# A change to a kernel

A Trainium2 kernel in raw Bass. Each change is traced through the code before it is run; then its result is given, and at the end why.

## The inputs

From the reference program:

~~~python
kernel_name = 'mk_prb_d1_jaxref_r4_7ad9c8'
~~~

The reference program's inputs, by name, type and shape:

~~~text
L0_attn_x: float32 [4, 1024, 256]
L0_attn_qkv_w: float32 [256, 768]
L0_attn_qkv_b: float32 [768]
L0_attn_rq_w: float32 [256, 64]
L0_attn_rq_b: float32 [64]
L0_attn_rkv_w: float32 [256, 128]
L0_attn_rkv_b: float32 [128]
L0_attn_rout_w: float32 [64, 256]
L0_attn_rout_b: float32 [256]
L0_attn_out_w: float32 [256, 256]
L0_attn_out_b: float32 [256]
L0_attn_gl_w: float32 [16, 1]
L0_attn_gr_w: float32 [16, 1]
L0_ffn_gate_w: float32 [64, 256]
L0_ffn_gate_bias: float32 [64]
L0_ffn_We_gate: float32 [64, 256, 128]
L0_ffn_We_up: float32 [64, 256, 128]
L0_ffn_We_down: float32 [64, 128, 256]
L0_ffn_Ws_gate: float32 [256, 128]
L0_ffn_Ws_up: float32 [256, 128]
L0_ffn_Ws_down: float32 [128, 256]
~~~

## The kernel

This version passes the check below. Parts that the changes do not touch are left out, as marked.

~~~python
from contextlib import ExitStack
import concourse.bass as bass
import concourse.mybir as mybir
from concourse.alu_op_type import AluOpType as ALU
ACT = mybir.ActivationFunctionType
AX_X = mybir.AxisListType.X
F32 = mybir.dt.float32
I32 = mybir.dt.int32
U32 = mybir.dt.uint32
BF16 = mybir.dt.bfloat16
P = 128
B, S, D = 4, 1024, 256
T = B * S
NB = T // P
BPS = S // P
DC = D // P
H, HD = 16, 16
HPC = P // HD
NPAIR = H // 2
LD, LH = 64, 4
LHD = LD // LH
VA = HD + 2
NLAT = 64
CH = S // NLAT
LPB = P // CH
PPC = NPAIR // DC
E, F, K = 64, 128, 8
G, TG = 8, 4
EPG = E // G
SCALE = 2.5
TILES = (T * K + E * (P - 1)) // P // 4 * 4 + 4
SLOTS = TILES * P
PAIRS = TILES // 2
PE_ROUND = 8
XS, YS = 4, 2
NX = 4
XN = 8
PER = NB // NX
HALF = NB // 2
MIX = 5
QT = -(-TILES // P)
RING = 8
WE = 3 * D
ROWS = 4
ROUND = 2.0 ** 23
MANY = 9
ZROWS = 4
FIRST_ROUND = 2
FILL = 3e38
EPS = 1e-5
NEG = -1e30
FLOOR = -1e20
TINY = 1e-30
def build(nc, A, out):
    with ExitStack() as ctx:
        def sb(name, shape, dt=F32):
            return ctx.enter_context(nc.sbuf_tensor(name, shape, dt))
        def ps(name, shape):
            return ctx.enter_context(nc.psum_tensor(name, shape, F32))
        def sem(name):
            return ctx.enter_context(nc.semaphore(name))
        x_all = sb("x_all", [P, NB, D])
        xT_all = sb("xT_all", [P, NB, DC, P])
        wqk = sb("wqk", [P, DC, 2 * D])
        wv = sb("wv", [P, DC, H, HD + 1])
        wrq = sb("wrq", [P, DC, 2 * LD])
        wrkv = sb("wrkv", [P, DC, 2 * LD])
        wout = sb("wout", [P, DC, D])
        wrout = sb("wrout", [P, D + H])
        wsg = sb("wsg", [P, DC, F])
        wsu = sb("wsu", [P, DC, F])
        wsd = sb("wsd", [F, D])
# ... lines 73 to 96 left out
        ra_t, rb_t, scores_t, sc_t = (table(n) for n in (0, 1, 3, 4))
        assert RING * WE <= 3 * NB * E
        ring_gu = shared_mem[:, 0:RING * 2 * D].rearrange("p (r c n) -> p r c n", r=RING, c=DC)
        ring_d = shared_mem[:, RING * 2 * D:RING * WE].rearrange("p (r n) -> p r n", r=RING)
        rows_in = shared_mem[:, 0:ROWS * K * D].rearrange("p (j k d) -> p j k d", j=ROWS, k=K)
        gbias = sb("gbias", [P, E])
        lower = sb("lower", [P, G, G])
        before = sb("before", [P, P], BF16)
# ... lines 105 to 120 left out
        ends_row = sb("ends_row", [1, E], I32)
        x_out_st = sb("x_out_st", [P, 2, D])
        idx_st = sb("idx_st", [P, ROWS, K], U32)
        xTs = sb("xTs", [P, DC, P])
        qz = sb("qz", [P, DC, HPC, P])
# ... lines 126 to 148 left out
        met = sb("met", [1, 4])
# ... lines 150 to 241 left out
        remote_ready = sem("remote_ready")
        remote_kept = sem("remote_kept")
        mix_steps = sem("mix_steps")
        z_ready = sem("z_ready")
        tz_ready = sem("tz_ready")
        local_kept = sem("local_kept")
        mixed_ready = sem("mixed_ready")
        mixed_turned = sem("mixed_turned")
        mixedT_ready = sem("mixedT_ready")
        out_ready = sem("out_ready")
        acc_done = sem("acc_done")
        stored = sem("stored")
        blocks_begun = sem("blocks_begun")
        cleared = sem("cleared")
        zeros_ready = sem("zeros_ready")
        route_steps = sem("route_steps")
        sel_ready = sem("sel_ready")
        ranks_ready = sem("ranks_ready")
        slots_ready = sem("slots_ready")
        tiles_ready = sem("tiles_ready")
        experts_known = sem("experts_known")
        words_ready = sem("words_ready")
        ranks_kept = sem("ranks_kept")
        scatter_in = [sem(f"scatter_in{j}") for j in range(2)]
        scattered = [sem(f"scattered{j}") for j in range(2)]
        weights_in = [sem(f"weights_in{j}") for j in range(2)]
        experts_ready = sem("experts_ready")
        pairs_done = sem("pairs_done")
        xs_in = [sem(f"xs_in{j}") for j in range(XS)]
        xs_turned = sem("xs_turned")
        xsT_ready = sem("xsT_ready")
        wt_ready = sem("wt_ready")
        gu_ready = sem("gu_ready")
        silu_ready = sem("silu_ready")
        h_ready = sem("h_ready")
        y_kept = sem("y_kept")
        y_out = [sem(f"y_out{j}") for j in range(YS)]
        idx_ready = sem("idx_ready")
        rows_ready = [sem(f"rows_ready{j}") for j in range(ROWS)]
        rows_landed = sem("rows_landed")
        weights_kept = sem("weights_kept")
        combine_steps = sem("combine_steps")
        combined = sem("combined")
        slot_rows = nc.dram_tensor("slot_rows", (SLOTS, D), F32, kind="Internal").ap()
        slot_outs = nc.dram_tensor("slot_outs", (SLOTS, D), F32, kind="Internal").ap()
        xn_tiles = nc.dram_tensor("xn_tiles", (NB, P, D), F32, kind="Internal").ap()
        slot_pairs = slot_rows.rearrange("(u a p) d -> u p a d", a=2, p=P)
        out_pairs = slot_outs.rearrange("(u a p) d -> u p a d", a=2, p=P)
        xt = A["L0_attn_x"].rearrange("b (t p) d -> p (b t) d", p=P)
        yt = out.rearrange("b (t p) d -> p (b t) d", p=P)
        rows = lambda w: w.rearrange("(c p) n -> p c n", p=P)
        col = lambda b, n: b.rearrange("(c p) -> p c", p=n)
        W_ALL = 16 * 20
        block = ctx.enter_context(nc.Block())
        @block.sync
        def _(sp):
            def load_x(n):
                t = slice(n * PER, (n + 1) * PER)
                sp.dma_start(x_all[:, t, :], xt[:, t, :]).then_inc(x_in[n], 16)
            load_x(0)
            sp.dma_start(gate_rows, A["L0_ffn_gate_w"]).then_inc(gate_in, 16)
            for n in range(1, NX):
                load_x(n)
            spread = lambda v: v.partition_broadcast(P)
            with nc.allow_non_contiguous_dma("biases, one value a partition"):
                sp.dma_start(gbias[:], spread(A["L0_ffn_gate_bias"])).then_inc(gate_in, 16)
                for dst, src in (
# ... lines 309 to 320 left out
                    (brq[0:LD, :], col(A["L0_attn_rq_b"], LD)),
                    (brq[LD:2 * LD, :], col(A["L0_attn_rq_b"], LD)),
                    (brk[:], col(A["L0_attn_rkv_b"], P)),
                    (brv[:], spread(A["L0_attn_rkv_b"][LD:2 * LD])),
                    (bout[:], spread(A["L0_attn_out_b"])),
                    (gl[:], spread(A["L0_attn_gl_w"].rearrange("d a -> (d a)"))),
                    (gr[:], spread(A["L0_attn_gr_w"].rearrange("d a -> (d a)"))),
                ):
                    sp.dma_start(dst, src).then_inc(w_in, 16)
                sp.wait_ge(wrout_cleared, 1)
                sp.dma_start(wrout[LD:LD + 1, 0:D], A["L0_attn_rout_b"].rearrange("(a d) -> a d", a=1)).then_inc(w_in, 16)
            for i in range(NB):
                sp.wait_ge(xn_staged, i + 1)
                sp.dma_start(xn_tiles[i], xn_st[:, i % XN, :]).then_inc(xn_out[i % XN], 16)
            clear = slot_rows.rearrange("(n p r) d -> n p (r d)", p=P, r=ZROWS)
            sp.wait_ge(zeros_ready, 1)
            with sp.Fori(0, SLOTS // (P * ZROWS)) as n:
                sp.dma_start(clear[n], zeros).then_inc(cleared, 16)
            sp.wait_ge(tiles_ready, 1)
            with nc.allow_non_contiguous_dma("a column to a row"):
                for q in range(QT):
                    sp.dma_start(expert_row[0:1, q * P:(q + 1) * P], tile_ei[:, q:q + 1]).then_inc(experts_known, 16)
            def stage_scatter(j, i, first):
                if not first:
                    sp.wait_ge(scattered[j], 16 * K * i)
                sp.dma_start(x_out_st[:, j, :], xn_tiles[2 * i + j]).then_inc(scatter_in[j], 16)
            sp.wait_ge(slots_ready, 1)
            for j in range(XN):
                sp.wait_ge(xn_out[j], 16 * (NB // XN))
            for j in range(2):
                stage_scatter(j, 0, True)
            with sp.Fori(1, NB // 2) as g:
                for j in range(2):
                    stage_scatter(j, g, False)
            for j in range(2):
                sp.wait_ge(scattered[j], 16 * K * NB // 2)
            sp.wait_ge(probs_turned, HALF * NPAIR)
            sp.wait_ge(masked, 2 * HALF * NPAIR)
            sp.wait_ge(probs, 2 * HALF * NPAIR)
            def load_pair(j, g, first):
                u = g * XS + j
                if not first:
                    sp.wait_ge(xs_turned, u - XS + 1)
                sp.dma_start(xs[:, j, :, :], slot_pairs[u]).then_inc(xs_in[j], 16)
            def store_pair(j, u):
                sp.wait_ge(y_kept, u + 1)
                sp.dma_start(out_pairs[u], ys[:, j % YS, :, :]).then_inc(y_out[j % YS], 16)
            for j in range(XS):
                load_pair(j, 0, True)
            with sp.Fori(1, PAIRS // XS) as g:
                for j in range(XS):
                    load_pair(j, g, False)
                    store_pair(j, (g - 1) * XS + j)
            for j in range(XS):
                store_pair(j, PAIRS - XS + j)
            for j in range(YS):
                sp.wait_ge(y_out[j], 16 * (PAIRS // YS))
            with sp.Fori(0, NB) as i:
                sp.wait_ge(combined, i + 1)
                sp.wait_ge(acc_done, i + 1)
                sp.dma_start(yt[:, i, :], x_all[:, i, :]).then_inc(stored, 16)
            sp.wait_ge(stored, 16 * NB)
        @block.gpsimd
        def _(pool):
            steps = 0
            def after(ins):
                nonlocal steps
                steps += 1
                ins.then_inc(pool_order, 1)
                pool.wait_ge(pool_order, steps)
            def fill(v, value, tests):
                for pattern, base, mult, op in tests:
                    after(nc.gpsimd.affine_select(out=v, in_=v, compare_op=op, fill=value, base=base,
                                                  pattern=pattern, channel_multiplier=mult))
# ... lines 395 to 398 left out
            after(nc.gpsimd.memset(eps[:], EPS))
            pool.sem_inc(ident_ready, 1)
            nc.gpsimd.memset(zeros, 0.0).then_inc(zeros_ready, 1)
            after(nc.gpsimd.memset(ones[:], 1.0))
# ... lines 403 to 430 left out
            pool.wait_ge(w_in, W_ALL)
            nc.gpsimd.tensor_scalar(brk[:], brk[:], float(CH), None, ALU.mult).then_inc(brk_ready, 1)
            def gate_column(dst, src, g, n):
                by_head = lambda x: x.rearrange("p (h d) -> p h d", d=HD)
                prod = by_head(gate_mul[:, 0:n * HD])
                after(nc.gpsimd.tensor_tensor(prod, by_head(src), g[:].unsqueeze(1).broadcast_to([P, n, HD]), ALU.mult))
                half = HD // 2
                while half > 1:
                    after(nc.gpsimd.tensor_tensor(prod[:, :, 0:half], prod[:, :, 0:half], prod[:, :, half:2 * half], ALU.add))
                    half //= 2
                after(nc.gpsimd.tensor_tensor(dst, prod[:, :, 0], prod[:, :, 1], ALU.add))
# ... lines 442 to 446 left out
            gate_column(wrout[:, D:D + H], wrout[:, 0:D], gr, H)
            pool.sem_inc(gate_cols, 1)
            with pool.Fori(0, NB // 2) as g:
                for j in range(2):
                    i = g * 2 + j
                    pool.wait_ge(xn_staged, i + 1)
                    pool.wait_ge(consts, 1)
                    nc.gpsimd.tensor_tensor(x_all[:, i, :], x_all[:, i, :], bout[:], ALU.add).then_inc(x_biased, 1)
            def stage_indices(j, t, n):
                pool.sem_inc(blocks_begun, 1)
                nc.gpsimd.tensor_copy(idx_st[:, j, :], slot_idx[:, t, :]).then_inc(idx_ready, 1)
            def load_expert(j, e, first):
                if not first:
                    end = pool.value_load(ends_row[0:1, bass.ds(e - RING, 1)], min_val=1, max_val=PAIRS + 1)
                    pool.wait_ge(pairs_done, end)
                r = e % RING
                pool.dma_start(ring_gu[:, r, :, 0:F], rows(A["L0_ffn_We_gate"][e])).then_inc(weights_in[j], 16)
                pool.dma_start(ring_gu[:, r, :, F:2 * F], rows(A["L0_ffn_We_up"][e])).then_inc(weights_in[j], 16)
                pool.dma_start(ring_d[:, r, :], A["L0_ffn_We_down"][e]).then_inc(weights_in[j], 16)
            def announce(j, g):
                pool.wait_ge(weights_in[j], 48 * (g + 1))
                pool.sem_inc(experts_ready, 1)
            def scatter(j, g, first=False, last=False):
                i = ROWS * g + j
                if not last:
                    if not first:
                        pool.wait_ge(scattered[(j + 1) % 2], 16 * K * ((ROWS // 2) * g + (j - 3) // 2 + 1))
                    stage_indices((j + 1) % ROWS, i + 1, i + 1)
                pool.wait_ge(scatter_in[j % 2], 16 * ((ROWS // 2) * g + j // 2 + 1))
                pool.wait_ge(idx_ready, i + 1)
                pool.sem_inc(blocks_begun, 1)
                for k in range(K):
                    pool.indirect_dma_start(slot_rows, bass.IndirectOffsetOnAxis(ap=idx_st[:, j, k:k + 1], axis=0),
                                            x_out_st[:, j % 2, :], None).then_inc(scattered[j % 2], 16)
            pool.wait_ge(slots_ready, 1)
            load_expert(0, 0, True)
            load_expert(1, 1, True)
            with pool.Fori(1, RING // 2) as g:
                for j in range(2):
                    announce(j, g - 1)
                    load_expert(j, 2 * g + j, True)
            pool.wait_ge(cleared, 16 * (SLOTS // (P * ZROWS)))
            pool.wait_ge(acc_done, FIRST_ROUND)
            stage_indices(0, 0, 0)
            for j in range(ROWS):
                scatter(j, 0, first=j < 3)
            with pool.Fori(1, NB // ROWS - 1) as g:
                for j in range(ROWS):
                    scatter(j, g)
            for j in range(ROWS):
                scatter(j, NB // ROWS - 1, last=j == ROWS - 1)
            with pool.Fori(RING // 2, E // 2) as g:
                for j in range(2):
                    announce(j, g - 1)
                    load_expert(j, 2 * g + j, False)
            for j in range(2):
                announce(j, E // 2 - 1)
            def announce_rows(j, g):
                pool.wait_ge(rows_ready[j], 16 * K * (g + 1))
                pool.sem_inc(rows_landed, 1)
            def gather(j, g, first=False, last=False):
                i = ROWS * g + j
                if not last:
                    if not first:
                        pool.wait_ge(rows_ready[(j + 1) % ROWS], 16 * K * (g + (j + 1) // ROWS))
                    stage_indices((j + 1) % ROWS, i + 1, NB + i + 1)
                if isinstance(g, int) and g == 0:
                    pool.wait_ge(idx_ready, NB + i + 1)
                    pool.sem_inc(blocks_begun, 1)
                else:
                    pool.wait_ge(combined, i - ROWS + 1)
                    pool.sem_inc(blocks_begun, 1)
                    pool.wait_ge(idx_ready, NB + i + 1)
                    pool.sem_inc(blocks_begun, 1)
                for k in range(K):
                    pool.indirect_dma_start(rows_in[:, j, k, :], None, slot_outs,
                                            bass.IndirectOffsetOnAxis(ap=idx_st[:, j, k:k + 1], axis=0)
                                            ).then_inc(rows_ready[j], 16)
                if not (isinstance(g, int) and i == 0):
                    announce_rows((j - 1) % ROWS, g + (j - 1) // ROWS)
            for j in range(2):
                pool.wait_ge(scattered[j], 16 * K * (NB // 2))
            for j in range(YS):
                pool.wait_ge(y_out[j], 16 * (PAIRS // YS))
            pool.wait_ge(weights_kept, 1)
            stage_indices(0, 0, NB)
            for j in range(ROWS):
                gather(j, 0, first=j < ROWS - 1)
            with pool.Fori(1, NB // ROWS - 1) as g:
                for j in range(ROWS):
                    gather(j, g)
            for j in range(ROWS):
                gather(j, NB // ROWS - 1, last=j == ROWS - 1)
            announce_rows(ROWS - 1, NB // ROWS - 1)
        @block.tensor
        def _(pe):
            mm = nc.tensor.matmul
            pe.wait_ge(gate_in, 32)
            pe.wait_ge(ident_ready, 1)
            for c in range(DC):
                last = nc.tensor.transpose(psM[:, c * E:(c + 1) * E], gate_rows[:, c * P:(c + 1) * P], ident[0:E, 0:E])
            last.then_inc(gw_turned, 1)
            pe.wait_ge(gw_ready, 1)
            def turn_x(m):
                pe.wait_ge(xn_staged, 2 * m + 2)
                if m >= 4:
                    pe.wait_ge(xT_kept, m - 3)
                for n in range(2):
                    for c in range(DC):
                        last = nc.tensor.transpose(turn_banks[m % 4][:, (n * DC + c) * P:(n * DC + c + 1) * P],
                                                   xn_st[:, (2 * m + n) % XN, c * P:(c + 1) * P], ident[:])
                last.then_inc(xn_turned, 1)
            def route(m):
                pe.wait_ge(xT_kept, m + 1)
                for i in (2 * m, 2 * m + 1):
                    for c in range(DC):
                        last = mm(logit_banks[i // PER][:, i % PER * E:(i % PER + 1) * E], xT_all[:, i, c, :], gateT[:, c, :],
                                  start=(c == 0), stop=(c == DC - 1))
                last.then_inc(logits, 1)
# ... lines 566 to 574 left out
            for n in range(4):
                mm((psS[:, n, :] if n < 2 else psT[:, n - 2, :]), before[:], sel_flat[:, n * 512:(n + 1) * 512], start=True, stop=True)
            for n, bank in enumerate((psQ, psV, psM, psO)):
                last = mm(bank[:], ones[:], sel_flat[:, n * 512:(n + 1) * 512], start=True, stop=True)
            last.then_inc(ranks_ready, 1)
            pe.wait_ge(ranks_kept, 1)
            pe.wait_ge(gate_cols, 1)
            def project_qk(i, nth):
                pe.wait_ge(xT_staged, i + 1)
                if nth:
                    pe.wait_ge(hs_ready, i)
                for m in range(2 * DC):
                    for c in range(DC):
                        last = mm(psQ[:, m * P:(m + 1) * P], wqk[:, c, m * P:(m + 1) * P], xTs[:, c, :],
                                  start=(c == 0), stop=(c == DC - 1))
                last.then_inc(qk_ready, 1)
            def project_v(i, nth):
                if nth > 1:
                    pe.wait_ge(acc_done, i - 1)
                if nth:
                    pe.wait_ge(v_kept, DC * i)
                    pe.wait_ge(rq_kept, i)
                for c in range(DC):
                    mm(psV[:, 0:D + H], xTs[:, c, :], wv[:, c].rearrange("p h d -> p (h d)"), start=(c == 0), stop=(c == DC - 1))
                for c in range(DC):
                    last = mm(psV[:, D + H:D + H + P], wrq[:, c, :], xTs[:, c, :], start=(c == 0), stop=(c == DC - 1))
                last.then_inc(v_ready, 1)
            def shared(i):
                pe.wait_ge(q_kept, DC * (i + 1))
                pe.wait_ge(k_kept, DC * (i + 1))
                for n, w in enumerate((wsg, wsu)):
                    for c in range(DC):
                        last = mm(psQ[:, n * P:(n + 1) * P], w[:, c, :], xTs[:, c, :], start=(c == 0), stop=(c == DC - 1))
                last.then_inc(sh_ready, 1)
            def turn_mixed(i, live):
                pe.wait_ge(mixed_ready, i + 1)
                if live:
                    pe.wait_ge(v_kept, DC * (i + 2))
                    pe.wait_ge(rq_kept, i + 2)
                else:
                    pe.wait_ge(acc_done, i)
                for c in range(DC):
                    last = nc.tensor.transpose(psV[:, c * P:(c + 1) * P],
                                               mixed[:].rearrange("p h d -> p (h d)")[:, c * P:(c + 1) * P], ident[:])
                last.then_inc(mixed_turned, 1)
            def out_project(i):
                pe.wait_ge(mixedT_ready, i + 1)
                pe.wait_ge(hs_kept, i + 1)
                for c in range(DC):
                    mm(psV[:, D:2 * D], mixedT[:, c, :], wout[:, c, :], start=(c == 0), stop=False)
                mm(psV[:, D:2 * D], hsT[:], wsd[:], start=False, stop=True).then_inc(out_ready, 1)
            def scores(i, p, nth):
                n = i * NPAIR + p
# ... lines 628 to 633 left out
                for par in range(2):
                    last = mm(psS[:, p % 2, par * 2 * P:(par + 1) * 2 * P], qz[:, c, (p % PPC) * 2 + par, :], kT[:, :, c, :],
                              start=True, stop=True)
                last.then_inc(s_ready, 1)
            def turn_probs(i, p, nth):
                n = i * NPAIR + p
                pe.wait_ge(probs, 2 * n + 2)
                if p >= 2 or nth:
                    pe.wait_ge(prT_ready, n - 1)
                for par in range(2):
                    for half in range(2):
                        last = nc.tensor.transpose(psT[:, p % 2, (2 * par + half) * P:(2 * par + half + 1) * P],
                                                   pr[:, p % 4, par, half * P:(half + 1) * P], ident[:])
                last.then_inc(probs_turned, 1)
# ... lines 648 to 659 left out
            def latent_kv(i, nth):
                pe.wait_ge(pooled, i + 1)
                if nth:
                    pe.wait_ge(remote_kept, i)
                for c in range(DC):
                    mm(psM[:, 0:NLAT], wrkv[:, c, :], pooledT[:, c, 0, :], start=(c == 0), stop=(c == DC - 1))
                for c in range(DC):
                    last = mm(psM[:, NLAT:NLAT + LD], pooledT[:, c, :, :].rearrange("p a n -> p (a n)"), wrkv[:, c, LD:2 * LD],
                              start=(c == 0), stop=(c == DC - 1))
                last.then_inc(lat_kv, 1)
            def latent_scores(i):
                pe.wait_ge(rk_kept, 3 * i + 3)
                pe.wait_ge(rq_kept, i + 1)
                mm(psM[:, 0:LH * NLAT], rqT[:], rkz[:].rearrange("p h n -> p (h n)"), start=True, stop=True).then_inc(lat_s, 1)
            def latent_turn(i):
                pe.wait_ge(lat_p, i + 1)
                flat = lpr[:].rearrange("p h n -> p (h n)")
                for n in range(2):
                    last = nc.tensor.transpose(psM[:, n * P:(n + 1) * P], flat[:, n * P:(n + 1) * P], ident[:])
                last.then_inc(lat_turned, 1)
            def latent_values(i):
                pe.wait_ge(lprT_ready, i + 1)
                for n in range(LH // 2):
                    last = mm(psM[:, 2 * n * (LHD + 1):2 * (n + 1) * (LHD + 1)], lprT[:, n, :],
                              rv[:, 2 * n:2 * n + 2, :].rearrange("p h d -> p (h d)"), start=True, stop=True)
                last.then_inc(lat_o, 1)
            def latent_out_turn(i):
                pe.wait_ge(lat_kept, i + 1)
                nc.tensor.transpose(psM[:, 0:P], lat[:], ident[:]).then_inc(lat_oT, 1)
            def latent_project(i):
                pe.wait_ge(latT_ready, i + 1)
                mm(psM[:, D - H:2 * D], latT[:], wrout[:], start=True, stop=True).then_inc(remote_ready, 1)
            def body(i, nth, live=True, tail=True, last_tail=True, ahead=True):
                for s in range(NPAIR):
                    if live:
# ... lines 695 to 725 left out
            def attention(start):
                nth = min(start, 2)
                project_qk(start, nth)
                body(start, nth, tail=False, last_tail=False)
                body(start + 1, max(nth, 1), last_tail=False)
                with pe.Fori(start + 2, start + HALF - 1) as i:
                    body(i, 2)
                body(start + HALF - 1, 2, ahead=False)
                body(start + HALF, 2, live=False)
                out_project(start + HALF - 1)
            def turn_tiles(j, u, turn, first):
                pe.wait_ge(xs_in[j], 16 * (turn + 1))
                if not first:
                    pe.wait_ge(xsT_ready, u - 1)
                for a in range(2):
                    for c in range(DC):
                        last = nc.tensor.transpose(psT[:, j % 2, (a * DC + c) * P:(a * DC + c + 1) * P],
                                                   xs[:, j, a, c * P:(c + 1) * P], ident[:])
                last.then_inc(xs_turned, 1)
            def experts_of(u):
                word = pe.value_load(pair_row[0:1, bass.ds(u, 1)], min_val=0, max_val=E * E - 1)
                return word % E, word // E
            def gate_up(j, u, first):
                if not first:
                    pe.wait_ge(h_ready, u - 1)
                pe.wait_ge(xsT_ready, u + 1)
                pe.wait_ge(wt_ready, u + 1)
                for a in range(2):
                    for n in range(2):
                        for c in range(DC):
                            last = mm(psS[:, j % 2, (2 * a + n) * P:(2 * a + n + 1) * P], wt[j % 2][:, a, c, n * F:(n + 1) * F],
                                      xsT[:, j % 2, a, c, :], start=(c == 0), stop=(c == DC - 1))
                last.then_inc(gu_ready, 1)
            def down(j, u, experts, first):
                pe.wait_ge(h_ready, u + 1)
                if not first:
                    pe.wait_ge(y_kept, u - 1)
                for a, e in enumerate(experts):
                    last = mm((psM, psO)[j % 2][:, a * D:(a + 1) * D], hT[:, j % 2, a, :], ring_d[:, e % RING, :],
                              start=True, stop=True)
                last.then_inc(pairs_done, 1)
            def round_of(g, first, final):
                u = g * PE_ROUND
                before = None if first else experts_of(u - 1)
                now = experts_of(u)
                for j in range(PE_ROUND):
                    more = not (final and j == PE_ROUND - 1)
                    if more:
                        turn_tiles((j + 1) % XS, u + j + 1, g * (PE_ROUND // XS) + (j + 1) // XS, first and j == 0)
                    if before:
                        down((j - 1) % XS, u + j - 1, before, first and j <= 2)
                    after = experts_of(u + j + 1) if more else None
                    if more:
                        gate_up((j + 1) % XS, u + j + 1, first and j == 0)
                    before, now = now, after
                return before
            def experts():
                turn_tiles(0, 0, 0, True)
                gate_up(0, 0, True)
                round_of(0, True, False)
                with pe.Fori(1, PAIRS // PE_ROUND - 1) as g:
                    round_of(g, False, False)
                last = round_of(PAIRS // PE_ROUND - 1, False, True)
                down(XS - 1, PAIRS - 1, last, False)
            attention(0)
            pe.wait_ge(words_ready, 1)
            pe.sem_inc(pairs_done, 1)
            experts()
            attention(HALF)
        @block.scalar
        def _(act):
            def keep_std(n):
                t = slice(n * PER, (n + 1) * PER)
                act.wait_ge(mv_done, 7 * (n + 1))
                nc.scalar.activation(std[:, t], var[:, t], ACT.Sqrt, bias=eps[:]).then_inc(std_done, 1)
            def keep_xT(m):
                act.wait_ge(xn_turned, m + 1)
                nc.scalar.copy(xT_all[:, 2 * m:2 * m + 2, :, :].rearrange("p n c t -> p (n c t)"), turn_banks[m % 4]).then_inc(xT_kept, 1)
            def keep_scores(n):
                act.wait_ge(logits, PER // 2 * (n + 1))
                nc.scalar.activation(scores_t[:, n * PER:(n + 1) * PER, :].rearrange("p t e -> p (t e)"), logit_banks[n],
                                     ACT.Sigmoid).then_inc(score_ready, 1)
# ... lines 808 to 821 left out
            def keep_k(i, c, nth):
                act.wait_ge(qk_ready, i + 1)
                if c > 0:
                    act.wait_ge(q_kept, DC * (i + 1))
                if nth:
                    act.wait_ge(s_ready, NPAIR * (i - 1) + PPC * (c + 1))
                act.wait_ge(consts, 1)
                nc.scalar.activation(kT[:, bass.ds(i % 2, 1), c, :].rearrange("p a t -> p (a t)"), psQ[:, (DC + c) * P:(DC + c + 1) * P], ACT.Identity,
                                     bias=bqk[:, DC + c:DC + c + 1]).then_inc(k_kept, 1)
            def keep_oa(i, nth):
                act.wait_ge(pv_pair, NPAIR * (i + 1))
                if nth:
                    act.wait_ge(mix_steps, MIX * i)
                nc.scalar.copy(oa[:].rearrange("p h d -> p (h d)"), psO[:, 0:H * VA]).then_inc(o_kept, 1)
            def keep_remote(i, nth):
                act.wait_ge(remote_ready, i + 1)
                if nth:
                    act.wait_ge(mixed_ready, i)
                nc.scalar.copy(remote_z[:], psM[:, D - H:2 * D]).then_inc(remote_kept, 1)
            def gate_tanh(i):
                act.wait_ge(z_ready, i + 1)
                nc.scalar.activation(tz[:], z[:], ACT.Tanh, scale=0.5).then_inc(tz_ready, 1)
            def keep_mixedT(i, nth):
                act.wait_ge(mixed_turned, i + 1)
                if nth:
                    act.wait_ge(out_ready, i)
                nc.scalar.copy(mixedT[:].rearrange("p c t -> p (c t)"), psV[:, 0:D]).then_inc(mixedT_ready, 1)
            def shared_tanh(i, nth):
                act.wait_ge(sh_ready, i + 1)
                if nth:
                    act.wait_ge(hs_ready, i)
                nc.scalar.activation(tg[:], psQ[:, 0:P], ACT.Tanh, scale=0.5).then_inc(tg_ready, 1)
            act.wait_ge(ranks_kept, 1)
            def exps(i, p, nth):
                n = i * NPAIR + p
                if p >= 4 or nth:
                    act.wait_ge(probs_turned, n - 3)
                for par in range(2):
                    act.wait_ge(masked, 2 * n + par + 1)
                    nc.scalar.activation(pr[:, p % 4, par, :], sm[:, p % 4, par, :], ACT.Exp,
                                         bias=nmax[:, p % 4, par:par + 1], scale=-1.0).then_inc(probs, 1)
            def keep_prT(i, p, nth):
                n = i * NPAIR + p
                act.wait_ge(probs_turned, n + 1)
                if p >= 2 or nth:
                    act.wait_ge(pv_pair, n - 1)
                nc.scalar.copy(prT[:, p % 2].rearrange("p a b t -> p (a b t)"), psT[:, p % 2, :]).then_inc(prT_ready, 1)
            def latent_exp(i, nth):
                act.wait_ge(lat_neg, i + 1)
                if nth:
                    act.wait_ge(lat_turned, i)
                nc.scalar.activation(lpr[:], lneg[:], ACT.Exp, scale=-1.0).then_inc(lat_p, 1)
            def keep_lprT(i):
                act.wait_ge(lat_turned, i + 1)
                nc.scalar.copy(lprT[:].rearrange("p a t -> p (a t)"), psM[:, 0:2 * P]).then_inc(lprT_ready, 1)
            def keep_latT(i):
                act.wait_ge(lat_oT, i + 1)
                nc.scalar.copy(latT[:], psM[:, 0:P]).then_inc(latT_ready, 1)
            def keep_hs(i, nth):
                act.wait_ge(hs_ready, i + 1)
                if nth:
                    act.wait_ge(out_ready, i)
                nc.scalar.copy(hsT[:], hs[:]).then_inc(hs_kept, 1)
            def body(i, nth, live=True, tail=True, ahead=True):
                for s in range(NPAIR):
                    if s == 0 and live:
# ... lines 888 to 913 left out
            def attention(start):
                nth = min(start, 2)
                keep_k(start, 0, nth)
                body(start, nth, tail=False)
                body(start + 1, max(nth, 1))
                with act.Fori(start + 2, start + HALF - 1) as i:
                    body(i, 2)
                body(start + HALF - 1, 2, ahead=False)
                body(start + HALF, 2, live=False)
            def keep_tiles(j, u, first):
                act.wait_ge(xs_turned, u + 1)
                if not first:
                    act.wait_ge(gu_ready, u - 1)
                nc.scalar.copy(xsT[:, j % 2].rearrange("p a c t -> p (a c t)"), psT[:, j % 2, :]).then_inc(xsT_ready, 1)
            def silu(j, u, first):
                act.wait_ge(gu_ready, u + 1)
                if not first:
                    act.wait_ge(h_ready, u - 1)
                nc.scalar.activation(sgT[:, j % 2, :, :], psS[:, j % 2, :].rearrange("p (a n) -> p a n", a=2)[:, :, 0:P],
                                     ACT.Silu).then_inc(silu_ready, 1)
            def keep_weights(j, u, first):
                if not first:
                    act.wait_ge(gu_ready, u - 1)
                for a in range(2):
                    e = act.value_load(expert_row[0:1, bass.ds(2 * u + a, 1)], min_val=0, max_val=E - 1)
                    act.wait_ge(experts_ready, e + 1)
                    last = nc.scalar.copy(wt[j % 2][:, a, :, :], ring_gu[:, e % RING, :, :])
                last.then_inc(wt_ready, 1)
            def step(j, g, nth, final):
                u = g * XS + j
                if not final:
                    keep_weights((j + 1) % XS, u + 1, nth == 0)
                silu(j, u, nth < 2)
                if not final:
                    keep_tiles((j + 1) % XS, u + 1, nth == 0)
            def experts():
                act.wait_ge(experts_known, 16 * QT)
                keep_weights(0, 0, True)
                keep_tiles(0, 0, True)
                for j in range(XS):
                    step(j, 0, j, False)
                with act.Fori(1, PAIRS // XS - 1) as g:
                    for j in range(XS):
                        step(j, g, MANY, False)
                for j in range(XS):
                    step(j, PAIRS // XS - 1, MANY, j == XS - 1)
# ... lines 960 to 968 left out
        def _(dve):
            v = nc.vector
            def measure(n):
# ... lines 972 to 979 left out
                dve.wait_ge(mv_done, 7 * n + 3)
                v.tensor_scalar(mean[:, t], mean[:, t], 0.5, None, ALU.mult).then_inc(mv_done, 1)
                v.tensor_tensor(mdif[:, t], mdif[:, t], mdif[:, t], ALU.mult).then_inc(mv_done, 1)
                v.tensor_scalar(var[:, t], var[:, t], 1.0 / D, None, ALU.mult).then_inc(mv_done, 1)
                dve.wait_ge(mv_done, 7 * n + 6)
                v.scalar_tensor_tensor(var[:, t], mdif[:, t], 0.25, var[:, t], ALU.mult, ALU.add).then_inc(mv_done, 1)
            def normalise(n):
                t = slice(n * PER, (n + 1) * PER)
                dve.wait_ge(std_done, n + 1)
                v.reciprocal(rstd[:, t], std[:, t]).then_inc(rstd_done, 1)
                dve.wait_ge(rstd_done, n + 1)
                for i in range(n * PER, (n + 1) * PER):
                    if i >= XN:
                        dve.wait_ge(xn_turned, (i - XN) // 2 + 1)
                        dve.wait_ge(xn_out[i % XN], 16 * (i // XN))
                    v.tensor_scalar(xn_st[:, i % XN, :], x_all[:, i, :], mean[:, i:i + 1], rstd[:, i:i + 1],
                                    ALU.subtract, ALU.mult).then_inc(xn_staged, 1)
            def keep_biased(n):
                dve.wait_ge(score_ready, n + 1)
                t = slice(n * PER, (n + 1) * PER)
                v.tensor_tensor(sc_t[:, t, :], scores_t[:, t, :], gbias[:].unsqueeze(1).broadcast_to([P, PER, E]),
                                ALU.add).then_inc(scores_kept, 1)
# ... lines 1002 to 1016 left out
            def bcast(ap, n, at):
                return ap.unsqueeze(at).broadcast_to([*ap.shape[:at], n, *ap.shape[at:]])
            n_route = 0
            def then(ins):
                nonlocal n_route
                n_route += 1
                ins.then_inc(route_steps, 1)
                dve.wait_ge(route_steps, n_route)
# ... lines 1025 to 1099 left out
            then(v.tensor_reduce(tile_e[:], tile_cmp[:], AX_X, ALU.add))
            ts(tile_ei[:], tile_e[:], float(E - 1), None, ALU.min).then_inc(tiles_ready, 1)
            then(tt(sc_t, sc_t, upto, ALU.add))
            then(tt(sc_t, sc_t, bcast(base, NB, 1), ALU.add))
# ... lines 1104 to 1106 left out
            then(last)
            ts(slot_idx[:], slot8[:], 1.0, None, ALU.subtract).then_inc(slots_ready, 1)
            def slot_weights(t, n, places):
                for k in places:
                    v.scalar_tensor_tensor(small[:, n * 2 + k // 4, (k % 4) * E:(k % 4 + 1) * E], sc_t[:, t, :], slot8[:, t, k:k + 1],
                                           scores_t[:, t, :], ALU.is_equal, ALU.mult, accum_out=w8[:, t, k:k + 1])
            def stage(i, nth):
                if nth:
                    dve.wait_ge(sh_ready, i)
                v.tensor_copy(xTs[:], xT_all[:, i, :, :]).then_inc(xT_staged, 1)
            def pool_chunks(i, blk, nth):
                if nth:
                    dve.wait_ge(lat_kv, i)
                dve.wait_ge(xT_staged, i + 1)
                src = xTs[:].rearrange("p c (n t) -> p c n t", t=CH)
                v.tensor_reduce(pooledT[:, :, 0, bass.ds(blk * LPB, LPB)], src, AX_X, ALU.add).then_inc(pool_sums, 1)
                dve.wait_ge(pool_sums, i + 1)
                v.tensor_copy(pooledT[:, :, 1, :], pooledT[:, :, 0, :]).then_inc(pooled, 1)
            def stage_mask(i, blk, nth):
                which = (blk + BPS - 1) // BPS + blk % 2
                if not isinstance(which, int):
                    which = dve.snap(which)
                if nth:
                    dve.wait_ge(masked, 2 * NPAIR * i)
                v.tensor_copy(mask[:], masks[:, bass.ds(which, 1), :].rearrange("p a t -> p (a t)")).then_inc(masks_staged, 1)
                dve.wait_ge(masks_staged, i + 1)
            def mix_step(ins, i, n):
                ins.then_inc(mix_steps, 1)
                return i * MIX + n
# ... lines 1136 to 1147 left out
            def mix(i):
                dve.wait_ge(tz_ready, i + 1)
                dve.wait_ge(mix_steps, i * MIX + 5)
                v.scalar_tensor_tensor(dif[:], bcast(tz[:], HD, 2), 1.0, dif[:], ALU.add, ALU.mult).then_inc(gdif_ready, 1)
                dve.wait_ge(gdif_ready, i + 1)
                v.scalar_tensor_tensor(mixed[:], dif[:], 0.5, remote, ALU.mult, ALU.add).then_inc(mixed_ready, 1)
            def keep_q(i, c, nth):
                if c == 0:
                    dve.wait_ge(k_kept, DC * i + 1)
                if nth:
                    dve.wait_ge(s_ready, NPAIR * (i - 1) + PPC * (c + 1))
                v.scalar_tensor_tensor(qz[:, c, :, :], bcast(psQ[:, c * P:(c + 1) * P], HPC, 1), bqk[:, c:c + 1],
                                       bcast(own_head[:], P, 2), ALU.add, ALU.mult).then_inc(q_kept, 1)
            def keep_v(i, c, nth):
                dve.wait_ge(v_ready, i + 1)
                if nth:
                    dve.wait_ge(pv_pair, NPAIR * (i - 1) + PPC * (c + 1))
                heads = slice(c * HPC, (c + 1) * HPC)
                v.tensor_tensor(va[:, bass.ds(i % 2, 1), heads, 0:HD + 1].rearrange("p a h d -> p (a h) d"), psV[:, 0:D + H].rearrange("p (h d) -> p h d", h=H)[:, heads, :],
                                bv[:, heads, :], ALU.add).then_inc(v_kept, 1)
            def keep_rq(i, nth):
                if nth:
                    dve.wait_ge(lat_s, i)
                v.tensor_scalar(rqT[:], psV[:, D + H:D + H + P], brq[:], None, ALU.add).then_inc(rq_kept, 1)
            def keep_rkv(i):
                dve.wait_ge(lat_kv, i + 1)
                v.scalar_tensor_tensor(rkz[:], bcast(psM[:, 0:NLAT], LH, 1), brk[:], bcast(rk_head[:], NLAT, 2),
                                       ALU.add, ALU.mult).then_inc(rk_kept, 1)
                for par in range(2):
                    r = slice(par * NLAT, (par + 1) * NLAT)
                    v.scalar_tensor_tensor(rv[r, par::2, 0:LHD],
                                           psM[r, NLAT:NLAT + LD].rearrange("p (h d) -> p h d", h=LH)[:, par::2, :], 1.0 / CH,
                                           brv[r, :].rearrange("p (h d) -> p h d", h=LH)[:, par::2, :],
                                           ALU.mult, ALU.add).then_inc(rk_kept, 1)
            def latent_max(i, blk):
                seen = blk * -LPB + (BPS - 1) * LPB
                if not isinstance(seen, int):
                    seen = dve.snap(seen)
                dve.wait_ge(lat_s, i + 1)
                v.tensor_tensor(lsm[:], psM[:, 0:LH * NLAT].rearrange("p (h n) -> p h n", h=LH), bcast(lat_wide[:, bass.ds(seen, NLAT)], LH, 1),
                                ALU.add).then_inc(lat_steps, 1)
                dve.wait_ge(lat_steps, 4 * i + 1)
                v.tensor_reduce(lmax[:], lsm[:], AX_X, ALU.max).then_inc(lat_steps, 1)
                dve.wait_ge(lat_steps, 4 * i + 2)
                v.scalar_tensor_tensor(lneg[:], bcast(lmax[:], NLAT, 2), FLOOR, lsm[:], ALU.max, ALU.subtract).then_inc(lat_neg, 1)
            def latent_out(i):
                dve.wait_ge(lat_o, i + 1)
                lo = psM[:, 0:LH * (LHD + 1)].rearrange("p (h d) -> p h d", h=LH)
                v.tensor_scalar(lden[:], lo[:, :, LHD], TINY, None, ALU.max).then_inc(lat_steps, 1)
                dve.wait_ge(lat_steps, 4 * i + 3)
                v.reciprocal(lrec[:], lden[:]).then_inc(lat_steps, 1)
                dve.wait_ge(lat_steps, 4 * i + 4)
                v.tensor_tensor(lat[:, 0:LD].rearrange("p (h d) -> p h d", h=LH), lo[:, :, 0:LHD], bcast(lrec[:], LHD, 2),
                                ALU.mult).then_inc(lat_kept, 1)
            def keep_shared(i, nth):
                dve.wait_ge(tg_ready, i + 1)
                v.scalar_tensor_tensor(sg[:], tg[:], 1.0, psQ[:, 0:P], ALU.add, ALU.mult).then_inc(sh_steps, 1)
                dve.wait_ge(sh_steps, i + 1)
                if nth:
                    dve.wait_ge(hs_kept, i)
                v.scalar_tensor_tensor(hs[:], sg[:], 0.5, psQ[:, P:2 * P], ALU.mult, ALU.mult).then_inc(hs_ready, 1)
            def accumulate(i):
                dve.wait_ge(out_ready, i + 1)
                v.tensor_tensor(x_all[:, i, :], psV[:, D:2 * D], x_all[:, i, :], ALU.add).then_inc(acc_done, 1)
            def mask_pair(i, p, nth):
                n = i * NPAIR + p
                dve.wait_ge(s_ready, n + 1)
                if p >= 4 or nth:
                    dve.wait_ge(probs, 2 * (n - 3))
                v.memset(met[:, p % 4:p % 4 + 1], 0.0)
                for par in range(2):
                    v.tensor_tensor_reduce(sm[:, p % 4, par, :], psS[:, p % 2, par * 2 * P:(par + 1) * 2 * P],
                                           mask[:], -1.0, -FLOOR, ALU.add, ALU.min,
                                           nmax[:, p % 4, par:par + 1]).then_inc(masked, 1)
            def body(i, blk, nth, live=True, tail=True, ahead=True, last_tail=True, next_blk=None, combining=False):
                if live:
                    stage_mask(i, blk, nth)
# ... lines 1225 to 1254 left out
            def combine(t, j, terms):
                for k in terms:
                    if k == 0:
                        dve.wait_ge(rows_landed, t + 1)
                    else:
                        dve.wait_ge(combine_steps, (K - 1) * t + k)
                    row = rows_in[:, bass.ds(j, 1), k, :].rearrange("p a d -> p (a d)")
                    ins = v.scalar_tensor_tensor(x_all[:, t, :], row, w8[:, t, k:k + 1], x_all[:, t, :], ALU.mult, ALU.add)
                    ins.then_inc(combine_steps if k < K - 1 else combined, 1)
# ... lines 1264 to 1282 left out
            def make_h(j, u, first):
                dve.wait_ge(silu_ready, u + 1)
                if not first:
                    dve.wait_ge(pairs_done, u)
                v.tensor_tensor(hT[:, j % 2, :, :], psS[:, j % 2, :].rearrange("p (a n) -> p a n", a=2)[:, :, P:2 * P],
                                sgT[:, j % 2, :, :], ALU.mult).then_inc(h_ready, 1)
            def keep_y(j, u, turn, first):
                dve.wait_ge(pairs_done, u + 2)
                if not first:
                    dve.wait_ge(y_out[j % YS], 16 * turn)
                v.tensor_copy(ys[:, j % YS, :, :].rearrange("p a d -> p (a d)"), (psM, psO)[j % 2][:]).then_inc(y_kept, 1)
            def step(j, g, nth):
                u = g * XS + j
                make_h(j, u, nth < 2)
                if nth > 0:
                    keep_y((j - 1) % XS, u - 1, 2 * g + (j + 1) // YS - 1, nth <= 2)
# ... lines 1299 to 1324 left out
_INS = ['L0_attn_x', 'L0_attn_qkv_w', 'L0_attn_qkv_b', 'L0_attn_rq_w', 'L0_attn_rq_b', 'L0_attn_rkv_w', 'L0_attn_rkv_b',
# ... lines 1326 to 1328 left out
def kernel(**inputs):
# ... lines 1330 to 1334 left out
    for name in _INS:
        arrays[f"in_{name}"] = np.ascontiguousarray(inputs[name])
        aps[name] = nc.dram_tensor(f"in_{name}", arrays[f"in_{name}"].shape, F32, kind="ExternalInput").ap()
    out = nc.dram_tensor("out", (B, S, D), F32, kind="ExternalOutput").ap()
# ... lines 1339 to 1342 left out
~~~

## The check

Each version is built for the chip and then run in the instruction-level simulator with its race detector on. The run must end, and the outputs must be finite and agree with the reference within bounds. A version can fail by a data race, a semaphore race, a deadlock, NaN or inf, wrong values, a read of memory that it has not written, or a refusal by the build. The simulator fills memory that was never written with NaN and refuses most reads of bytes that still belong to an earlier tile.

## Change 1, to the kernel above

~~~diff
--- before.py
+++ after.py
@@ -45,7 +45,7 @@
 ROUND = 2.0 ** 23
 MANY = 9
 ZROWS = 4
-FIRST_ROUND = 2
+IN_FLIGHT = 2
 FILL = 3e38
 EPS = 1e-5
 NEG = -1e30
@@ -476,25 +476,29 @@
                 pool.wait_ge(idx_ready, i + 1)
                 pool.sem_inc(blocks_begun, 1)
                 for k in range(K):
+                    if k >= IN_FLIGHT:
+                        pool.wait_ge(scattered[j % 2], 16 * (K * ((ROWS // 2) * g + j // 2) + k - IN_FLIGHT + 1))
+                        pool.sem_inc(blocks_begun, 1)
+                    elif not (isinstance(g, int) and i == 0):
+                        pool.wait_ge(scattered[(j - 1) % 2], 16 * (K * ((ROWS // 2) * g + (j - 1) // 2 + 1) + k - IN_FLIGHT + 1))
+                        pool.sem_inc(blocks_begun, 1)
                     pool.indirect_dma_start(slot_rows, bass.IndirectOffsetOnAxis(ap=idx_st[:, j, k:k + 1], axis=0),
                                             x_out_st[:, j % 2, :], None).then_inc(scattered[j % 2], 16)
             pool.wait_ge(slots_ready, 1)
-            load_expert(0, 0, True)
-            load_expert(1, 1, True)
-            with pool.Fori(1, RING // 2) as g:
-                for j in range(2):
-                    announce(j, g - 1)
-                    load_expert(j, 2 * g + j, True)
             pool.wait_ge(cleared, 16 * (SLOTS // (P * ZROWS)))
-            pool.wait_ge(acc_done, FIRST_ROUND)
             stage_indices(0, 0, 0)
             for j in range(ROWS):
                 scatter(j, 0, first=j < 3)
+                for e in range(j * RING // ROWS, (j + 1) * RING // ROWS):
+                    load_expert(e % 2, e, True)
             with pool.Fori(1, NB // ROWS - 1) as g:
                 for j in range(ROWS):
                     scatter(j, g)
             for j in range(ROWS):
                 scatter(j, NB // ROWS - 1, last=j == ROWS - 1)
+            for j in range(2):
+                pool.wait_ge(weights_in[j], 48 * (RING // 2))
+            pool.sem_inc(experts_ready, RING - 2)
             with pool.Fori(RING // 2, E // 2) as g:
                 for j in range(2):
                     announce(j, g - 1)
@@ -519,6 +523,12 @@
                     pool.wait_ge(idx_ready, NB + i + 1)
                     pool.sem_inc(blocks_begun, 1)
                 for k in range(K):
+                    if k >= IN_FLIGHT:
+                        pool.wait_ge(rows_ready[j], 16 * (K * g + k - IN_FLIGHT + 1))
+                        pool.sem_inc(blocks_begun, 1)
+                    elif not (isinstance(g, int) and i == 0):
+                        pool.wait_ge(rows_ready[(j - 1) % ROWS], 16 * (K * (g + (j - 1) // ROWS + 1) + k - IN_FLIGHT + 1))
+                        pool.sem_inc(blocks_begun, 1)
                     pool.indirect_dma_start(rows_in[:, j, k, :], None, slot_outs,
                                             bass.IndirectOffsetOnAxis(ap=idx_st[:, j, k:k + 1], axis=0)
                                             ).then_inc(rows_ready[j], 16)
~~~

### Trace

1. Hunks in order.
 - Constant: `FIRST_ROUND = 2` goes and `IN_FLIGHT = 2` comes.
 - `scatter`: before each indirect DMA there is a new wait, either on `scattered[j % 2]` (k >= 2) or on `scattered[(j - 1) % 2]` (k < 2, not block 0). Each is followed by an increment of `blocks_begun`.
 - Expert ring: the opening loads and the `Fori(1, RING // 2)` go, and so does the `acc_done` wait. Loads 0..7 now follow scatters 0..3, two each.
 - After the scatters: waits on `weights_in[0]` and `weights_in[1]`, then `experts_ready` rises by RING - 2.
 - `gather`: the same pair of waits on `rows_ready[j]` and `rows_ready[(j - 1) % ROWS]`.

2. Name check. The only printed use of `FIRST_ROUND` was `pool.wait_ge(acc_done, FIRST_ROUND)`, which is removed. `IN_FLIGHT` is a module constant that the closures read. This closes for the printed lines.

3. Does removing the `acc_done` wait expose memory? The scatter reads `idx_st`, filled from `slot_idx`, which `slots_ready` guards. It reads `x_out_st`, guarded by `scatter_in`, and writes `slot_rows`, guarded by `cleared`, which reaches 16 * (SLOTS // 512). None of these is written by the first two attention blocks in the printed lines. The `x_all` accumulation is not touched by a scatter, which reads `xn_tiles` copies. The wait paced the work; no printed buffer relied on it.

4. Are the moved ring loads still safe? `ring_gu` and `ring_d` occupy `shared_mem[:, 0:RING * WE]` = 8 * 768 = 6144 elements, and 3 * NB * E = 3 * 32 * 64 = 6144. The live tables 3 and 4, `scores_t` and `sc_t`, are presumably above that (`table` is left out). `pool.wait_ge(slots_ready, 1)` still precedes every load, and the loads are only later than before. For e = 0..7, `range(j * 8 // 4, (j + 1) * 8 // 4)` gives 0,1 / 2,3 / 4,5 / 6,7, so each ring slot is filled once.

5. Weight counts. Each parity gets four experts of three DMAs: 4 * 48 = 192, and the wait is 48 * (8 // 2) = 192. That is the full total, so no subset can satisfy it. `experts_ready` then rises by 6. The later loop starts at g = 4 with `announce(0, 3)`, also 192, making 7, and `announce(1, 3)` makes 8. The old code had announced 6 by the same point. Later `announce(j, g - 1)` waits cover everything issued on that semaphore, since `load_expert(j, ...)` comes after. This part holds.

6. Can the new arrangement hang? ScalarE's `keep_weights` waits for `experts_ready`, now raised only after all scatters. The scatters depend on `scatter_in`, which sync raises after `scattered[j]` reaches 128 * i; sync is not waiting for experts there. The pair loads need scatters finished in any case. No cycle appears.

7. Reachability of the scatter thresholds. Block 0 (g = 0, j = 0): k = 0,1 issue freely; k = 2 waits for `scattered[0]` >= 16 * (0 + 1) = 16; k = 7 waits for 96. Block 1: k = 0 waits for `scattered[0]` >= 16 * (8 - 1) = 112, k = 1 for 128. Block g = 3, j = 0: `(j - 1) // 2` = -1, so `scattered[1]` >= 16 * (8 * 6 - 1) = 752 and then 768; six odd blocks contribute 6 * 128 = 768. Last block (g = 7, j = 3), k = 7: 16 * (8 * 15 + 6) = 2016 of 2048. All are reachable, so there is no deadlock.

8. What can satisfy the threshold of 16 in block 0? Two DMAs are outstanding, k = 0 and k = 1, and both execute `.then_inc(scattered[j % 2], 16)` on the same semaphore. The wait wants the first to have finished. The Trainium skill's DMA page states that each of 16 engines posts its own +1, and that when two DMAs in flight share one semaphore, an intermediate threshold can be filled by the later one's early completions. With 9 from k = 0 and 7 from k = 1 the wait passes with neither complete. Even taken as whole increments of 16, k = 1's could be the one that meets it.

9. Does queue order on GpSimd rescue that? Both go through the same issuing engine, but that page says DMAs on one queue are not ordered in completion and that nothing orders them across the 16 engines. No wait lies between k = 0 and k = 1 of block 0. From k = 3 on the same holds: threshold 32 with k = 0, 1, 2 issued (48) can be met by several combinations. Hence these waits can be met by different increments.

10. Do the older waits have this form? `scattered` was waited for at 128 * n with no later block of that parity issued, since `scatter_in` for the next block follows sync's wait at 128 * i. `xs_in`, `xn_out` and `y_out` each have one DMA between waits, and `weights_in` covers all three. Those thresholds equal everything issued; the new ones do not. The new form is a different discipline.

11. Is memory harmed by the early pass? Within a block all eight scatters read the same stable `x_out_st` and write distinct slots. Reuse of `idx_st` and `x_out_st` stays behind full 128 * n counts. So the data would be right; the defect is in the semaphore alone.

12. Gather. Block 0: k = 2 waits for `rows_ready[0]` >= 16 with two outstanding, the same pattern. Block 1, k = 0 waits for `rows_ready[0]` >= 112 with 128 issued; k = 1 waits for 128, which is full. For g = 4, j = 0: `rows_ready[3]` >= 16 * (32 - 1) = 496 of 512. The last block (g = 7, j = 3), k = 7, waits for 16 * (56 + 6) = 992 of 1024. All reachable, and ambiguous in the same way. Actual reads of `rows_in` stay behind `announce_rows`, at the full 128 * (g + 1).

13. Weighing. Data, space, ring counts and progress all close. The outstanding fault is the partial threshold at k = 2 of the first scatter, which two unordered DMA completions can meet; it recurs through scatters and gathers. The remaining doubt is whether the detector treats completions from one GpSimd queue as ordered. The forecast is a semaphore race reported on `scattered[0]` in the first scatter block.

Verdict before the run: it fails with a semaphore race (chance of passing: 27 in 100).

### Result

The version failed with a semaphore race.

~~~text
SemaphoreRace: Pool (I-498) waits for semaphore $193 scattered0 >= 16, which can be met by Pool (I-493) (incremented it to 16) and also by Pool (I-496) (incremented it to 32): on hardware the wait may pass after either.
~~~

## Trying a fix

Step 8 found it: I-493 (k = 0) and I-496 (k = 1) both raise scattered0 while I-498 waits for 16. A repair needs one semaphore per in-flight place, keeping IN_FLIGHT = 2, with every other wait recounted; step 12's rows_ready has the same slip.

~~~diff
--- before.py
+++ after.py
@@ -278,5 +278,5 @@
         y_out = [sem(f"y_out{j}") for j in range(YS)]
         idx_ready = sem("idx_ready")
-        rows_ready = [sem(f"rows_ready{j}") for j in range(ROWS)]
+        rows_ready = [sem(f"rows_ready{j}") for j in range(IN_FLIGHT)]
         rows_landed = sem("rows_landed")
         weights_kept = sem("weights_kept")
@@ -343,5 +343,6 @@
             def stage_scatter(j, i, first):
                 if not first:
-                    sp.wait_ge(scattered[j], 16 * K * i)
+                    for n in range(IN_FLIGHT):
+                        sp.wait_ge(scattered[n], 16 * (K // IN_FLIGHT) * (2 * i + j - 1))
                 sp.dma_start(x_out_st[:, j, :], xn_tiles[2 * i + j]).then_inc(scatter_in[j], 16)
             sp.wait_ge(slots_ready, 1)
@@ -467,9 +468,7 @@
                 pool.wait_ge(weights_in[j], 48 * (g + 1))
                 pool.sem_inc(experts_ready, 1)
-            def scatter(j, g, first=False, last=False):
+            def scatter(j, g, last=False):
                 i = ROWS * g + j
                 if not last:
-                    if not first:
-                        pool.wait_ge(scattered[(j + 1) % 2], 16 * K * ((ROWS // 2) * g + (j - 3) // 2 + 1))
                     stage_indices((j + 1) % ROWS, i + 1, i + 1)
                 pool.wait_ge(scatter_in[j % 2], 16 * ((ROWS // 2) * g + j // 2 + 1))
@@ -477,17 +476,14 @@
                 pool.sem_inc(blocks_begun, 1)
                 for k in range(K):
-                    if k >= IN_FLIGHT:
-                        pool.wait_ge(scattered[j % 2], 16 * (K * ((ROWS // 2) * g + j // 2) + k - IN_FLIGHT + 1))
-                        pool.sem_inc(blocks_begun, 1)
-                    elif not (isinstance(g, int) and i == 0):
-                        pool.wait_ge(scattered[(j - 1) % 2], 16 * (K * ((ROWS // 2) * g + (j - 1) // 2 + 1) + k - IN_FLIGHT + 1))
+                    if k >= IN_FLIGHT or not (isinstance(g, int) and i == 0):
+                        pool.wait_ge(scattered[k % IN_FLIGHT], 16 * (K // IN_FLIGHT * i + k // IN_FLIGHT))
                         pool.sem_inc(blocks_begun, 1)
                     pool.indirect_dma_start(slot_rows, bass.IndirectOffsetOnAxis(ap=idx_st[:, j, k:k + 1], axis=0),
-                                            x_out_st[:, j % 2, :], None).then_inc(scattered[j % 2], 16)
+                                            x_out_st[:, j % 2, :], None).then_inc(scattered[k % IN_FLIGHT], 16)
             pool.wait_ge(slots_ready, 1)
             pool.wait_ge(cleared, 16 * (SLOTS // (P * ZROWS)))
             stage_indices(0, 0, 0)
             for j in range(ROWS):
-                scatter(j, 0, first=j < 3)
+                scatter(j, 0)
                 for e in range(j * RING // ROWS, (j + 1) * RING // ROWS):
                     load_expert(e % 2, e, True)
@@ -507,11 +503,10 @@
                 announce(j, E // 2 - 1)
             def announce_rows(j, g):
-                pool.wait_ge(rows_ready[j], 16 * K * (g + 1))
+                for n in range(IN_FLIGHT):
+                    pool.wait_ge(rows_ready[n], 16 * (K // IN_FLIGHT) * (ROWS * g + j + 1))
                 pool.sem_inc(rows_landed, 1)
-            def gather(j, g, first=False, last=False):
+            def gather(j, g, last=False):
                 i = ROWS * g + j
                 if not last:
-                    if not first:
-                        pool.wait_ge(rows_ready[(j + 1) % ROWS], 16 * K * (g + (j + 1) // ROWS))
                     stage_indices((j + 1) % ROWS, i + 1, NB + i + 1)
                 if isinstance(g, int) and g == 0:
@@ -524,13 +519,10 @@
                     pool.sem_inc(blocks_begun, 1)
                 for k in range(K):
-                    if k >= IN_FLIGHT:
-                        pool.wait_ge(rows_ready[j], 16 * (K * g + k - IN_FLIGHT + 1))
-                        pool.sem_inc(blocks_begun, 1)
-                    elif not (isinstance(g, int) and i == 0):
-                        pool.wait_ge(rows_ready[(j - 1) % ROWS], 16 * (K * (g + (j - 1) // ROWS + 1) + k - IN_FLIGHT + 1))
+                    if k >= IN_FLIGHT or not (isinstance(g, int) and i == 0):
+                        pool.wait_ge(rows_ready[k % IN_FLIGHT], 16 * (K // IN_FLIGHT * i + k // IN_FLIGHT))
                         pool.sem_inc(blocks_begun, 1)
                     pool.indirect_dma_start(rows_in[:, j, k, :], None, slot_outs,
                                             bass.IndirectOffsetOnAxis(ap=idx_st[:, j, k:k + 1], axis=0)
-                                            ).then_inc(rows_ready[j], 16)
+                                            ).then_inc(rows_ready[k % IN_FLIGHT], 16)
                 if not (isinstance(g, int) and i == 0):
                     announce_rows((j - 1) % ROWS, g + (j - 1) // ROWS)
@@ -542,5 +534,5 @@
             stage_indices(0, 0, NB)
             for j in range(ROWS):
-                gather(j, 0, first=j < ROWS - 1)
+                gather(j, 0)
             with pool.Fori(1, NB // ROWS - 1) as g:
                 for j in range(ROWS):
~~~

Each semaphore now has one DMA in flight, and the next is issued only after its full count. Coarser waits in sync and announce_rows stay safe because later increments follow the counted ones. The removed index waits are covered: block i - 3 is complete once block i - 1 is issued. Both scatter semaphores still end at 2048. Risks are left-out waits that assume the old assignment and a fault the first message hid; both look small. Chance of passing: 83 in 100.

The patched version passed the check.

The run confirms the patch under the check; it was not run on a chip. It cures the fault in both loops: a semaphore's next DMA is issued only after its full count. Both places in flight and the moved weight loads stay. Given up are the separate counts per block parity and per row buffer, and the index waits, already implied by the pacing. No run tested the gather or the removed waits alone.

## Why change 1 failed

The deciding rule is that of the skill's DMA page: engines finish independently, so a second DMA in flight on one semaphore can fill an intermediate count. Before the change, each wait on a block's semaphore asked for whole blocks of 128, with later increments either not yet issued or ordered behind the counted ones.

On a chip the early pass would only loosen the limit of two in flight. The first kernel issued all eight of a block unthrottled, and reuse of `idx_st` and `x_out_st`, and `announce_rows`, wait for full totals of 128 per block. By the printed code the data is unharmed (not run).

The trace in hindsight. The forecast was right. Step 8 decided it, and step 9 removed the appeal to queue order. Step 10 is false in two places. The older Pool wait in `scatter` asks for `16 * K * ((ROWS // 2) * g + (j - 3) // 2 + 1)` when block i - 1, of the same parity, is already issued: before block 3 it asks for 128 on `scattered[0]` with 256 issued. It is unambiguous because block 2 was issued after `scatter_in`, which follows sync's own wait for that 128. Nor are all the new thresholds partial: the k = 1 wait across blocks asks for the full total, as step 12 itself says of 128. Neither slip touches the k = 2 wait. Step 12's "ambiguous in the same way" is likewise too wide: its k = 1 waits across blocks ask for all that is issued on their semaphore, and only that total can meet them. The recount agrees: 752 and 768 at block 12, 2016 in the last scatter block, 496 and 992 in the gathers, 192 for the weights. Step 4's "presumably above that" rests on the left-out `table`, and step 11's "distinct slots" on left-out slot arithmetic. The result settles step 13's doubt for this wait: the completions of these two DMAs from one GpSimd queue are not treated as ordered. The gather waits of step 12 have the same fault but were not reached; the patched version picks `rows_ready` by `k % IN_FLIGHT` instead.

To carry over. When a change adds a wait on a semaphore that several DMAs raise, compare its threshold with everything that may already be issued there. If a DMA beyond the count may be in flight, and it was not issued after a wait that secured the counted increments, its completions can help to meet the threshold. Such DMAs can be given separate semaphores or be issued behind a wait that secures the counted increments, or the wait can ask for the total of all that is issued.
